# Causal attention: moving the diagonal mask of the row-maximum pass from TensorE to a fused VectorE add-and-max

A Trainium2 kernel in raw Bass, reviewed for correctness before it was run.

## The reference

~~~python
import numpy as np
import jax
import jax.numpy as jnp
def _softmax(x, axis=-1):
    return jax.nn.softmax(x, axis=axis)
def _gelu(x):
    return jax.nn.gelu(x, approximate=True)
def _silu(x):
    return jax.nn.silu(x)
def _sigmoid(x):
    return jax.nn.sigmoid(x)
def _layernorm(x, axis=-1, eps=1e-05):
    m = jnp.mean(x, axis=axis, keepdims=True)
    v = jnp.var(x, axis=axis, keepdims=True)
    return (x - m) / jnp.sqrt(v + eps)
def _scatter_add(tgt, idx, src, axis=0):
    return tgt.at[idx].add(src)
def _segment_sum(src, seg, n):
    return jax.ops.segment_sum(src, seg, n)
kernel_name = 'mk_hybrid_d1_jaxref_r8_733ad4'
def setup_inputs(seed: int=0):
    np.random.seed(seed)
    _w = jnp.asarray
    def _L0_attn_a_setup():
        import jax, jax.numpy as jnp
        import numpy as np
        B, S, D = (2, 1024, 128)
        NH = 4
        DH = D // NH
        DHID = 2 * DH
        CHUNK = 256
        BASE_LR_INV = float(np.log(np.expm1(0.001)))
        NS_COEFFS = ((4.0848, -6.8946, 2.927), (3.9505, -6.3029, 2.6377), (3.7418, -5.5913, 2.3037), (2.8769, -3.1427, 1.2046), (2.8366, -3.0525, 1.2012))
        def rms_norm(x, w, eps=1e-06):
            return x * jax.lax.rsqrt(jnp.mean(x * x, axis=-1, keepdims=True) + eps) * w
        def l2_normalize(x):
            return x / (jnp.linalg.norm(x, axis=-1, keepdims=True) + 1e-05)
        def silu(x):
            return x * jax.nn.sigmoid(x)
        def newton_schulz5(G):
            trans = G.shape[1] > G.shape[2]
            X = jnp.swapaxes(G, 1, 2) if trans else G
            X = X / (jnp.linalg.norm(X, axis=(1, 2), keepdims=True) + 1e-07)
            for a, b, c in NS_COEFFS:
                A = X @ jnp.swapaxes(X, 1, 2)
                Bm = b * A + c * (A @ A)
                X = a * X + Bm @ X
            return jnp.swapaxes(X, 1, 2) if trans else X
        ks = jax.random.split(jax.random.key(seed), 8)
        f32 = jnp.float32
        return {'hidden_states': jax.random.normal(ks[0], (B, S, D), f32), 'qkv_w': jax.random.normal(ks[1], (3 * D, D), f32) / np.sqrt(D), 'q_norm_w': jnp.ones((D,), f32), 'k_norm_w': jnp.ones((D,), f32), 'lr_proj_w': jax.random.normal(ks[2], (3 * NH, D), f32) / np.sqrt(D), 'lr_proj_b': jnp.zeros((3 * NH,), f32), 'w0': jax.random.normal(ks[3], (NH, DHID, DH), f32) / np.sqrt(DH), 'w1': jax.random.normal(ks[4], (NH, DH, DHID), f32) / np.sqrt(DHID), 'w2': jax.random.normal(ks[5], (NH, DHID, DH), f32) / np.sqrt(DH)}
    _L0_attn_a_in = _L0_attn_a_setup()
    def _L0_attn_b_setup():
        import jax, jax.numpy as jnp
        import numpy as np
        N_HEADS = 16
        def _rope_cos_sin(hs, T, dtype):
            t = jnp.arange(1, T + 1, dtype=dtype)[:, None]
            i = jnp.arange(hs // 2, dtype=dtype)
            theta = (1.0 / 10000.0) ** (2.0 * i / hs)
            ang = t * theta
            return (jnp.cos(ang), jnp.sin(ang))
        def _apply_rope(u, cos, sin):
            ue = u[..., ::2]
            uo = u[..., 1::2]
            real = cos * ue - sin * uo
            out = jnp.stack([real, jnp.zeros_like(real)], axis=-1)
            return out.reshape(u.shape)
        key = jax.random.key(seed)
        ks = jax.random.split(key, 6)
        B, T, H = (2, 256, 128)
        scale = 0.02
        return {'x': jax.random.normal(ks[0], (B, T, H), dtype=jnp.float32), 'Wq': jax.random.normal(ks[1], (H, H), dtype=jnp.float32) * scale, 'bq': jnp.zeros((H,), dtype=jnp.float32), 'Wk': jax.random.normal(ks[2], (H, H), dtype=jnp.float32) * scale, 'bk': jnp.zeros((H,), dtype=jnp.float32), 'Wv': jax.random.normal(ks[3], (H, H), dtype=jnp.float32) * scale, 'bv': jnp.zeros((H,), dtype=jnp.float32), 'Wo': jax.random.normal(ks[4], (H, H), dtype=jnp.float32) * scale, 'bo': jnp.zeros((H,), dtype=jnp.float32)}
    _L0_attn_b_in = _L0_attn_b_setup()
    def _L0_ffn_setup():
        import jax, jax.numpy as jnp
        import numpy as np
        NUM_EXPERTS = 8
        TOP_K = 2
        CAPACITY_FACTOR = 1.25
        key = jax.random.key(seed)
        ks = jax.random.split(key, 5)
        B, S, D, H, E = (4, 256, 128, 256, NUM_EXPERTS)
        scale = 0.02
        return {'x': jax.random.normal(ks[0], (B, S, D), dtype=jnp.float32), 'gate_w': jax.random.normal(ks[1], (E, D), dtype=jnp.float32) * scale, 'gate_proj_w': jax.random.normal(ks[2], (E, H, D), dtype=jnp.float32) * scale, 'up_proj_w': jax.random.normal(ks[3], (E, H, D), dtype=jnp.float32) * scale, 'down_proj_w': jax.random.normal(ks[4], (E, D, H), dtype=jnp.float32) * scale}
    _L0_ffn_in = _L0_ffn_setup()
    _d = {'L0_attn_a_hidden_states': _L0_attn_a_in['hidden_states'], 'L0_attn_a_qkv_w': _L0_attn_a_in['qkv_w'], 'L0_attn_a_q_norm_w': _L0_attn_a_in['q_norm_w'], 'L0_attn_a_k_norm_w': _L0_attn_a_in['k_norm_w'], 'L0_attn_a_lr_proj_w': _L0_attn_a_in['lr_proj_w'], 'L0_attn_a_lr_proj_b': _L0_attn_a_in['lr_proj_b'], 'L0_attn_a_w0': _L0_attn_a_in['w0'], 'L0_attn_a_w1': _L0_attn_a_in['w1'], 'L0_attn_a_w2': _L0_attn_a_in['w2'], 'L0_attn_b_Wq': _L0_attn_b_in['Wq'], 'L0_attn_b_bq': _L0_attn_b_in['bq'], 'L0_attn_b_Wk': _L0_attn_b_in['Wk'], 'L0_attn_b_bk': _L0_attn_b_in['bk'], 'L0_attn_b_Wv': _L0_attn_b_in['Wv'], 'L0_attn_b_bv': _L0_attn_b_in['bv'], 'L0_attn_b_Wo': _L0_attn_b_in['Wo'], 'L0_attn_b_bo': _L0_attn_b_in['bo'], 'L0_ffn_gate_w': _L0_ffn_in['gate_w'], 'L0_ffn_gate_proj_w': _L0_ffn_in['gate_proj_w'], 'L0_ffn_up_proj_w': _L0_ffn_in['up_proj_w'], 'L0_ffn_down_proj_w': _L0_ffn_in['down_proj_w']}
    _x0 = _d['L0_attn_a_hidden_states']
    _d['L0_attn_a_hidden_states'] = jax.random.normal(jax.random.fold_in(jax.random.key(seed), 1), (4, 1024, 128), dtype=_x0.dtype)
    del _x0
    return _d
def reference(L0_attn_a_hidden_states, L0_attn_a_qkv_w, L0_attn_a_q_norm_w, L0_attn_a_k_norm_w, L0_attn_a_lr_proj_w, L0_attn_a_lr_proj_b, L0_attn_a_w0, L0_attn_a_w1, L0_attn_a_w2, L0_attn_b_Wq, L0_attn_b_bq, L0_attn_b_Wk, L0_attn_b_bk, L0_attn_b_Wv, L0_attn_b_bv, L0_attn_b_Wo, L0_attn_b_bo, L0_ffn_gate_w, L0_ffn_gate_proj_w, L0_ffn_up_proj_w, L0_ffn_down_proj_w):
    def _L0_attn_a_ref(hidden_states, qkv_w, q_norm_w, k_norm_w, lr_proj_w, lr_proj_b, w0, w1, w2):
        import jax, jax.numpy as jnp
        import numpy as np
        B, S, D = (2, 1024, 128)
        NH = 4
        DH = D // NH
        DHID = 2 * DH
        CHUNK = 256
        BASE_LR_INV = float(np.log(np.expm1(0.001)))
        NS_COEFFS = ((4.0848, -6.8946, 2.927), (3.9505, -6.3029, 2.6377), (3.7418, -5.5913, 2.3037), (2.8769, -3.1427, 1.2046), (2.8366, -3.0525, 1.2012))
        def rms_norm(x, w, eps=1e-06):
            return x * jax.lax.rsqrt(jnp.mean(x * x, axis=-1, keepdims=True) + eps) * w
        def l2_normalize(x):
            return x / (jnp.linalg.norm(x, axis=-1, keepdims=True) + 1e-05)
        def silu(x):
            return x * jax.nn.sigmoid(x)
        def newton_schulz5(G):
            trans = G.shape[1] > G.shape[2]
            X = jnp.swapaxes(G, 1, 2) if trans else G
            X = X / (jnp.linalg.norm(X, axis=(1, 2), keepdims=True) + 1e-07)
            for a, b, c in NS_COEFFS:
                A = X @ jnp.swapaxes(X, 1, 2)
                Bm = b * A + c * (A @ A)
                X = a * X + Bm @ X
            return jnp.swapaxes(X, 1, 2) if trans else X
        b, s, d = hidden_states.shape
        qkv = hidden_states @ qkv_w.T
        q, k, v = jnp.split(qkv, 3, axis=-1)
        q = rms_norm(q, q_norm_w)
        k = rms_norm(k, k_norm_w)
        def to_heads(x):
            return x.reshape(b, s, NH, DH).transpose(0, 2, 1, 3).reshape(b * NH, s, DH)
        q = l2_normalize(to_heads(q))
        k = l2_normalize(to_heads(k))
        v = to_heads(v)
        lr = jax.nn.softplus(hidden_states @ lr_proj_w.T + lr_proj_b + BASE_LR_INV)
        lr = lr.reshape(b, s, NH, 3).transpose(0, 2, 1, 3).reshape(b * NH, s, 3)
        W0 = jnp.tile(w0, (b, 1, 1))
        W1 = jnp.tile(w1, (b, 1, 1))
        W2 = jnp.tile(w2, (b, 1, 1))
        n0 = jnp.linalg.norm(W0, axis=2, keepdims=True)
        n1 = jnp.linalg.norm(W1, axis=2, keepdims=True)
        n2 = jnp.linalg.norm(W2, axis=2, keepdims=True)
        nc = s // CHUNK
        def chunked(x):
            return x.reshape(b * NH, nc, CHUNK, -1).transpose(1, 0, 2, 3)
        qc, kc, vc, lrc = (chunked(q), chunked(k), chunked(v), chunked(lr))
        def renorm(w, n):
            return w / (jnp.linalg.norm(w, axis=2, keepdims=True) + 1e-05) * n
        def step(carry, xs):
            W0, W1, W2 = carry
            qi, ki, vi, li = xs
            l0, l1, l2 = (li[..., 0], li[..., 1], li[..., 2])
            gq = silu(jnp.einsum('bhd,bcd->bhc', W0, qi))
            hq = jnp.einsum('bhd,bcd->bhc', W2, qi)
            o = jnp.einsum('boh,bhc->bco', W1, gq * hq)
            gba = jnp.einsum('bhd,bcd->bhc', W0, ki)
            hbm = jnp.einsum('bhd,bcd->bhc', W2, ki)
            sg = silu(gba)
            hidden = sg * hbm
            dhid = jnp.einsum('boh,bco->bhc', W1, vi)
            dhbm = dhid * sg
            dgate = dhid * hbm
            sig = jax.nn.sigmoid(gba)
            dgba = dgate * sig * (1 + gba * (1 - sig))
            dw1 = jnp.einsum('bco,bhc,bc->boh', vi, hidden, l1)
            dw0 = jnp.einsum('bhc,bcd,bc->bhd', dgba, ki, l0)
            dw2 = jnp.einsum('bhc,bcd,bc->bhd', dhbm, ki, l2)
            dw0, dw1, dw2 = (newton_schulz5(dw0), newton_schulz5(dw1), newton_schulz5(dw2))
            W0 = renorm(W0 + dw0, n0)
            W1 = renorm(W1 + dw1, n1)
            W2 = renorm(W2 + dw2, n2)
            return ((W0, W1, W2), o)
        _, os_ = jax.lax.scan(step, (W0, W1, W2), (qc, kc, vc, lrc))
        out = os_.transpose(1, 0, 2, 3).reshape(b * NH, s, DH)
        return out.reshape(b, NH, s, DH).transpose(0, 2, 1, 3).reshape(b, s, d)
    def _L0_attn_b_ref(x, Wq, bq, Wk, bk, Wv, bv, Wo, bo):
        import jax, jax.numpy as jnp
        import numpy as np
        N_HEADS = 16
        def _rope_cos_sin(hs, T, dtype):
            t = jnp.arange(1, T + 1, dtype=dtype)[:, None]
            i = jnp.arange(hs // 2, dtype=dtype)
            theta = (1.0 / 10000.0) ** (2.0 * i / hs)
            ang = t * theta
            return (jnp.cos(ang), jnp.sin(ang))
        def _apply_rope(u, cos, sin):
            ue = u[..., ::2]
            uo = u[..., 1::2]
            real = cos * ue - sin * uo
            out = jnp.stack([real, jnp.zeros_like(real)], axis=-1)
            return out.reshape(u.shape)
        B, T, H = x.shape
        nh = N_HEADS
        hs = H // nh
        def proj(W, b):
            y = jnp.einsum('bth,oh->bto', x, W) + b
            return y.reshape(B, T, nh, hs).transpose(0, 2, 1, 3)
        Q = proj(Wq, bq)
        K = proj(Wk, bk)
        V = proj(Wv, bv)
        cos, sin = _rope_cos_sin(hs, T, x.dtype)
        Q = _apply_rope(Q, cos, sin)
        K = _apply_rope(K, cos, sin)
        scores = jnp.einsum('bhqd,bhkd->bhqk', Q, K) * (1.0 / jnp.sqrt(jnp.asarray(hs, x.dtype)))
        causal = jnp.tril(jnp.ones((T, T), dtype=bool))
        scores = jnp.where(causal, scores, jnp.asarray(-10000000000.0, x.dtype))
        att = jax.nn.softmax(scores, axis=-1)
        y = jnp.einsum('bhqk,bhkd->bhqd', att, V)
        y = y.transpose(0, 2, 1, 3).reshape(B, T, H)
        return jnp.einsum('bth,oh->bto', y, Wo) + bo
    def _L0_ffn_ref(x, gate_w, gate_proj_w, up_proj_w, down_proj_w):
        import jax, jax.numpy as jnp
        import numpy as np
        NUM_EXPERTS = 8
        TOP_K = 2
        CAPACITY_FACTOR = 1.25
        B, S, D = x.shape
        E, K = (NUM_EXPERTS, TOP_K)
        T = B * S
        xf = x.reshape(T, D)
        logits = xf @ gate_w.T
        probs = jax.nn.softmax(logits, axis=-1)
        top_p, top_i = jax.lax.top_k(probs, K)
        w = top_p / (jnp.sum(top_p, axis=-1, keepdims=True) + 1e-09)
        capacity = int(CAPACITY_FACTOR * T / E)
        oh = jax.nn.one_hot(top_i, E, dtype=jnp.int32)
        rank = jnp.cumsum(oh, axis=0) - 1
        my_rank = jnp.sum(rank * oh, axis=-1)
        keep = (my_rank < capacity).astype(w.dtype)
        comb = jnp.einsum('tk,tke->te', w * keep, oh.astype(w.dtype))
        out = jnp.zeros_like(xf)
        for e in range(E):
            g = jax.nn.silu(xf @ gate_proj_w[e].T)
            u = xf @ up_proj_w[e].T
            y = g * u @ down_proj_w[e].T
            out = out + comb[:, e:e + 1] * y
        return out.reshape(B, S, D)
    x = L0_attn_a_hidden_states
    x = x + _L0_attn_a_ref(_layernorm(x, axis=-1), L0_attn_a_qkv_w, L0_attn_a_q_norm_w, L0_attn_a_k_norm_w, L0_attn_a_lr_proj_w, L0_attn_a_lr_proj_b, L0_attn_a_w0, L0_attn_a_w1, L0_attn_a_w2)
    x = x + _L0_ffn_ref(_layernorm(x, axis=-1), L0_ffn_gate_w, L0_ffn_gate_proj_w, L0_ffn_up_proj_w, L0_ffn_down_proj_w)
    x = x + _L0_attn_b_ref(_layernorm(x, axis=-1), L0_attn_b_Wq, L0_attn_b_bq, L0_attn_b_Wk, L0_attn_b_bk, L0_attn_b_Wv, L0_attn_b_bv, L0_attn_b_Wo, L0_attn_b_bo)
    x = x + _L0_ffn_ref(_layernorm(x, axis=-1), L0_ffn_gate_w, L0_ffn_gate_proj_w, L0_ffn_up_proj_w, L0_ffn_down_proj_w)
    return x
_drawn_inputs = setup_inputs
def setup_inputs(seed=0):
    import zlib
    import numpy as np
    out = dict(_drawn_inputs(seed))
    spreads = {'L0_attn_a_q_norm_w': (1.0, 0.6),
     'L0_attn_a_k_norm_w': (1.0, 0.6),
     'L0_attn_a_lr_proj_b': (0.0, 0.8),
     'L0_attn_b_bq': (0.0, 0.8),
     'L0_attn_b_bk': (0.0, 0.8),
     'L0_attn_b_bv': (0.0, 0.319),
     'L0_attn_b_bo': (0.0, 0.1)}
    factors = {'L0_attn_a_qkv_w': 3.211,
     'L0_attn_a_lr_proj_w': 4.31,
     'L0_attn_a_w0': 3.553,
     'L0_attn_a_w1': 3.625,
     'L0_attn_a_w2': 3.532,
     'L0_attn_b_Wq': 8.0,
     'L0_attn_b_Wk': 8.0,
     'L0_attn_b_Wv': 8.0,
     'L0_ffn_gate_w': 5.689,
     'L0_ffn_gate_proj_w': 4.97,
     'L0_ffn_up_proj_w': 4.962,
     'L0_ffn_down_proj_w': 4.965}
    for name, (base, spread) in spreads.items():
        noise = np.random.default_rng([zlib.crc32(name.encode()), seed]).standard_normal(out[name].shape)
        drawn = base * np.exp(spread * noise) if base else spread * noise
        out[name] = jnp.asarray(drawn.astype(out[name].dtype))
    for name, factor in factors.items():
        out[name] = (out[name] * factor).astype(out[name].dtype)
    return out
~~~

## The kernel before

This version passed the check below.

Parts that the change does not touch are left out, as marked.

~~~python
import concourse.bass as bass
from concourse import mybir
import math
from contextlib import ExitStack
F32, F32R, BF16, I32 = mybir.dt.float32, mybir.dt.float32r, mybir.dt.bfloat16, mybir.dt.int32
ALU = mybir.AluOpType
ACT = mybir.ActivationFunctionType
AX = mybir.AxisListType
P = 128
BATCH, SEQ, D = 4, 1024, 128
TOKENS = BATCH * SEQ
LN_EPS = 1e-5
EXPERTS = 8
CAPACITY = int(1.25 * TOKENS / EXPERTS)
GROUP = 512
BUFFERS = 2
TILES = SEQ // P
HEADS, HS = 16, 8
ROT = HS // 2
QUAD = 4
SCORE_SCALE = float(HS) ** -0.5
FW_HEADS, FW_D, FW_HID = 4, 32, 64
CHUNK = 256
CHUNKS = SEQ // CHUNK
BASE_LR_INV = math.log(math.expm1(0.001))
NEWTON = ((4.0848, -6.8946, 2.927), (3.9505, -6.3029, 2.6377), (3.7418, -5.5913, 2.3037),
          (2.8769, -3.1427, 1.2046), (2.8366, -3.0525, 1.2012))
MASKED = -1e30
def fast_weight_inputs(nc, x_in, tok_out, t_out, w_in, lr_bias, norm_w, consts):
    ctx = ExitStack()
    with ctx:
        sb = lambda n, shape, dt=F32: ctx.enter_context(nc.sbuf_tensor(f"prep_{n}", shape, dt))
        ps = lambda n, shape: ctx.enter_context(nc.psum_tensor(f"prep_{n}", shape, F32))
        sem = lambda n: ctx.enter_context(nc.semaphore(f"prep_{n}"))
        W = 3 * D + 3 * FW_HEADS
# ... lines 36 to 58 left out
        L = 3 * FW_HEADS
# ... lines 60 to 78 left out
        SETUP = 1
# ... lines 80 to 176 left out
        def _(pe):
# ... lines 178 to 181 left out
            def project(b, started):
# ... lines 183 to 186 left out
                for j in range(TILES):
                    if j >= 4:
                        pe.wait_ge(raw_done, b * TILES + (j - 3))
                    nc.tensor.matmul(psW[j % 4][:, 0:W], xT[:, j * P:(j + 1) * P], w[:], start=True, stop=True).then_inc(w_psum, 1)
            def batch(b, s, left):
                if left:
# ... lines 193 to 204 left out
        def _(dve):
            def statistics(b):
# ... lines 207 to 212 left out
                last.then_inc(stats_done, 1)
            def normalize(b, after_transposes=True):
                dve.wait_ge(rstd_done, b + 1)
                if after_transposes:
# ... lines 217 to 220 left out
            def batch(b, s, left):
                dve.wait_ge(raw_done, (b + 1) * TILES)
                nc.vector.tensor_tensor(z[:], raw[s][:, :, 3 * D:W], bias[:].unsqueeze(1).broadcast_to([P, TILES, L]), ALU.add)
                dve.drain()
                nc.vector.scalar_tensor_tensor(za[:], z[:], -1.0, z[:], ALU.mult, ALU.max).then_inc(z_done, 1)
                nc.vector.tensor_tensor(qk[:], raw[s][:, :, 0:2 * D], nw[:].unsqueeze(1).broadcast_to([P, TILES, 2 * D]), ALU.mult).then_inc(scaled, 1)
                dve.wait_ge(raw_squares, b + 1)
                nc.vector.reduce_sum(ms[:], raw_sq[:].rearrange("p j (k d) -> p (j k) d", d=D), AX.X).then_inc(raw_sums, 1)
                if left > 1:
                    statistics(b + 2)
                dve.wait_ge(qk_squares, b + 1)
                nc.vector.reduce_sum(hs2[:].rearrange("p a h -> p (a h)"), qk_sq[:].rearrange("p j (k d) -> p (j k) d", d=FW_D), AX.X).then_inc(qk_sums, 1)
                dve.wait_ge(u_done, b + 1)
                nc.vector.tensor_scalar(y1[:], u[:], 1.0, None, ALU.add).then_inc(y1_done, 1)
# ... lines 235 to 251 left out
                dve.drain()
                nc.vector.scalar_tensor_tensor(lr[:], z[:], 0.0, ln[:], ALU.max, ALU.add).then_inc(lr_done, 1)
                dve.wait_ge(roots_done, b + 1)
                dve.wait_ge(rms_done, b + 1)
# ... lines 256 to 282 left out
def fast_weight_stage(nc, x_in, x_out, tok_in, t_in, w_start, consts, expert):
    H, HID, DH = FW_HEADS, FW_HID, FW_D
    ctx = ExitStack()
    with ctx:
        sb = lambda n, shape, dt=F32: ctx.enter_context(nc.sbuf_tensor(f"fw_{n}", shape, dt))
        sem = lambda n: ctx.enter_context(nc.semaphore(f"fw_{n}"))
# ... lines 289 to 305 left out
        X = sb("X", [P, 3, BATCH, HID])
        Y = [sb(f"Y{e}", [P, 3, BATCH // 2, P]) for e in range(2)]
# ... lines 308 to 312 left out
        A = [sb(f"A{g}", [P, BATCH, P]) for g in range(3)]
        T1 = [sb(f"T1{g}", [P, BATCH, P]) for g in range(3)]
        M = [sb(f"M{g}", [P, BATCH, P]) for g in range(3)]
# ... lines 316 to 321 left out
        banks = ctx.enter_context(nc.psum_tensor("fw_banks", [P, 8, 512], F32))
# ... lines 323 to 330 left out
        IT = len(NEWTON)
        QUERY_AT = {1: 1, 3: 2}
        BANKS = (0, 5)
        zeros = sb("zeros", [P, ZEROS])
        zeros_set = sem("zeros_set")
        SETUP = 5
# ... lines 337 to 345 left out
        def _(sp):
# ... lines 347 to 371 left out
            for region in expert["to_clear"]:
                spread = region.rearrange("(p r) n -> p (r n)", p=P)
                size = 8 * region.shape[1]
                times = spread.shape[1] // size
                sp.dma_start(spread.rearrange("p (a n) -> p a n", n=size), zeros[:, 0:size].unsqueeze(1).broadcast_to([P, times, size])).then_inc(expert["cleared"], 16)
            with sp.Fori(0, CHUNKS - 1) as c:
                wait(sp, dw_psum, c + 1)
# ... lines 379 to 451 left out
        def _(pe):
# ... lines 453 to 511 left out
            with pe.Fori(0, CHUNKS - 1) as c:
# ... lines 513 to 519 left out
                wait(pe, rs_done, c + 1)
                nc.tensor.matmul(banks[:, 0, 0:12], block_ones[:], rs[:], start=True, stop=True).then_inc(fro_psum, 1)
                query(c, 0)
                output(c, 0)
# ... lines 524 to 558 left out
        def _(dve):
# ... lines 560 to 563 left out
            def sum_state_squares():
                nc.vector.tensor_tensor(sq[:], state[:].rearrange("p g n -> p (g n)"), state[:].rearrange("p g n -> p (g n)"), ALU.mult)
                dve.drain()
                nc.vector.reduce_sum(ssq[:, 0:16], sq[:, 0:512].rearrange("p (a n) -> p a n", n=DH), AX.X)
                nc.vector.reduce_sum(ssq[:, 16:20], sq[:, 512:768].rearrange("p (a n) -> p a n", n=HID), AX.X).then_inc(norm_sq, 1)
            def distribute(c):
                dve.wait_ge(turned, c + 1)
# ... lines 571 to 601 left out
            with dve.Fori(0, CHUNKS - 1) as c:
# ... lines 603 to 619 left out
                dve.drain()
                nc.vector.reduce_sum(rs[:], sq[:].rearrange("p (a n) -> p a n", n=HID), AX.X).then_inc(rs_done, 1)
                dve.wait_ge(fro_psum, c + 1)
                nc.vector.tensor_copy(fro[:], banks[:, 0, 0:12]).then_inc(fro_done, 1)
# ... lines 624 to 668 left out
LISTS = 2 * EXPERTS
SLOTS = LISTS * CAPACITY
LIST_TILES = CAPACITY // P
EXPERT_TILES = 2 * LIST_TILES
ROW = D + 2
ZEROS = 8 * ROW
def expert_weights(nc, ctx, whole, gate_proj, up_proj, down_proj, cleared):
    sb = lambda n, dt=F32, of=ctx: of.enter_context(nc.sbuf_tensor(f"expert_{n}", [P, EXPERTS, 2 * P], dt))
# ... lines 677 to 679 left out
    return {
        **parts, "wg": wg, "wu": wu, "wd": wd[:].rearrange("p e (k d) -> p e k d", k=2),
        "loads": ((wg, gate_proj), (wu, up_proj), (wd, down_proj.rearrange("p e k d -> p e (k d)"))),
        "loaded": ctx.enter_context(nc.semaphore("expert_weights_loaded")),
        "cleared": ctx.enter_context(nc.semaphore("expert_buffers_cleared")), "to_clear": cleared,
    }
def expert_stage(nc, name, x_in, x_out, slots, sides, gate_w, weights, consts, split_weights):
    quarters, tiles, TILE_COUNT = BATCH, TILES, TOKENS // P
    BLOCKS = [(0, 4), (4, 8), (8, EXPERT_TILES)]
    PER = len(BLOCKS)
    blocks = EXPERTS * PER
    PARTS = 4
    ctx = ExitStack()
    with ctx:
        sb = lambda n, shape, dt=F32: ctx.enter_context(nc.sbuf_tensor(f"{name}_{n}", shape, dt))
        ps = lambda n, shape: ctx.enter_context(nc.psum_tensor(f"{name}_{n}", shape, F32))
        sems = []
        def sem(n):
            sems.append(nc.alloc_semaphore(name=f"{name}_{n}"))
# ... lines 699 to 766 left out
        SETUP = 5
# ... lines 768 to 841 left out
        def _(act):
# ... lines 843 to 861 left out
            def hi(n):
                size = P * (BLOCKS[n % PER][1] - BLOCKS[n % PER][0])
                act.wait_ge(t_psum, n + 1)
                if n >= 2:
                    act.wait_ge(gu_done, 2 * (n - 1))
                nc.scalar.activation(xT_hi[n % 2][:, 0:size], ps_t[n % 2][:, 0:size], ACT.Copy).then_inc(hi_done, 1)
            hi(0)
            for n in range(blocks):
                size = P * (BLOCKS[n % PER][1] - BLOCKS[n % PER][0])
                for k in range(2):
                    act.wait_ge(gu_done, 2 * n + k + 1)
                    if n >= 1:
                        act.wait_ge(hid_done, 2 * (n - 1) + k + 1)
                    nc.scalar.activation(gated[k][:, 0:size], ps_g[k][:, 0:size], ACT.Silu).then_inc(silu_done, 1)
                    if k == 0 and n + 1 < blocks:
                        hi(n + 1)
# ... lines 878 to 959 left out
        def _(dve):
# ... lines 961 to 989 left out
            def choose(k):
# ... lines 991 to 998 left out
                dve.drain()
                nc.vector.reduce_max(pick[:], eq[:], AX.X)
                dve.drain()
                return nc.vector.tensor_tensor(chosen[:, 0:tiles, k], eq[:], row(pick[:]), ALU.is_equal)
# ... lines 1003 to 1016 left out
            def places(b):
# ... lines 1018 to 1027 left out
                dve.drain()
                nc.vector.reduce_sum(kept[:], within[:], AX.X)
                nc.vector.tensor_tensor(rank[:], rank[:], chosen[:, 0:tiles], ALU.mult)
                dve.drain()
                nc.vector.reduce_sum(place[:], rank[:], AX.X)
                dve.drain()
                nc.vector.tensor_tensor(place[:], place[:], spare_slot[:, token], ALU.subtract)
# ... lines 1035 to 1075 left out
            def lo(n):
                size = P * (BLOCKS[n % PER][1] - BLOCKS[n % PER][0])
                dve.wait_ge(hi_done, n + 1)
                nc.vector.tensor_tensor(xT_lo[n % 2][:, 0:size], ps_t[n % 2][:, 0:size], xT_hi[n % 2][:, 0:size].bitcast(F32), ALU.subtract).then_inc(lo_done, 1)
            def weigh(n):
                e, (first, end) = n // PER, BLOCKS[n % PER]
# ... lines 1082 to 1088 left out
            for n in range(blocks):
                e, size = n // PER, P * (BLOCKS[n % PER][1] - BLOCKS[n % PER][0])
                for k in range(2):
                    if k == 1 and n + 1 < blocks:
                        lo(n + 1)
                    dve.wait_ge(silu_done, 2 * n + k + 1)
                    if n >= 2:
                        dve.wait_ge(y_psum, n - 1)
                    nc.vector.tensor_tensor(hid[n % 2][k][:, 0:size], gated[k][:, 0:size], ps_u[k][:, 0:size], ALU.mult).then_inc(hid_done, 1)
                if n >= 1:
                    weigh(n - 1)
                if n % PER == PER - 1 and e + 1 < EXPERTS:
                    returns(e + 1)
            weigh(blocks - 1)
            for b in range(quarters):
                dve.wait_ge(side_loaded[b % 2], (b // 2 + 1) * 32)
                mine = x[:, b * tiles:(b + 1) * tiles]
                nc.vector.tensor_tensor(side[b % 2][0][:], side[b % 2][0][:], side[b % 2][1][:], ALU.add)
                dve.drain()
                nc.vector.tensor_tensor(mine, mine, side[b % 2][0][:], ALU.add).then_inc(summed, 1)
    nc.clear_and_free_semaphores(sems)
    nc.all_engine_barrier()
def causal_attention_stage(nc, x_in, x_out, w_qkv, b_qkv, w_o, b_o, consts):
    ctx = ExitStack()
    with ctx:
        sb = lambda n, shape, dt=F32: ctx.enter_context(nc.sbuf_tensor(f"att_{n}", shape, dt))
        ps = lambda n, shape: ctx.enter_context(nc.psum_tensor(f"att_{n}", shape, F32))
        sem = lambda n: ctx.enter_context(nc.semaphore(f"att_{n}"))
        wqkv = sb("wqkv", [P, 3 * D])
        wo = sb("wo", [P, D])
        bias = sb("bias", [P, 3 * D])
        bo = sb("bo", [P, D])
        ident = sb("ident", [P, P])
        identb = sb("identb", [P, P], BF16)
        mask_f = sb("mask_f", [P, 2, P])
        mask = sb("mask", [P, 2, P], BF16)
        cs = sb("cs", [P, TILES, 2, ROT])
        negh = sb("negh", [P, TILES])
        xb = sb("xb", [P, TILES, D])
        res = sb("res", [P, TILES, D])
        stats = sb("stats", [P, TILES, 6])
        mv = sb("mv", [P, TILES, 2])
        vareps = sb("vareps", [P, TILES])
        rstd = sb("rstd", [P, TILES])
        xn = sb("xn", [P, TILES, D])
        xT = sb("xT", [P, SEQ])
        qkv = sb("qkv", [P, TILES, 3 * D])
        JH = TILES * HEADS
        turned = [sb(f"turned{k}", [P, JH, ROT]) for k in range(2)]
        turned2 = [sb(f"turned2{k}", [P, JH, ROT]) for k in range(2)]
        parts = [sb(f"parts{k}", [P, JH, 3, ROT], BF16) for k in range(2)]
        q_rows, k_rows = (sb(n, [P, JH, 32], BF16) for n in ("q_rows", "k_rows"))
        qm_rows = [sb(f"qm_rows{s}", [P, TILES, QUAD, 32], BF16) for s in range(2)]
        v1 = sb("v1", [P, JH, 32])
        kT = [[sb(f"kT{s}{h}", [P, SEQ], BF16) for h in range(QUAD)] for s in range(HEADS // QUAD)]
        kT_all = sb("kT_all", [P, SEQ], BF16)
        q1T = [sb(f"q1T{s}", [P, SEQ], BF16) for s in range(2)]
        q2T = [sb(f"q2T{s}", [P, SEQ], BF16) for s in range(2)]
        mx = sb("mx", [P, 2, TILES, QUAD])
        nm = sb("nm", [P, TILES, QUAD])
        nm2 = sb("nm2", [P, TILES, QUAD])
        prob = [sb(f"prob{s}", [P, 2, 512]) for s in range(4)]
        oT = sb("oT", [P, 2, 512])
        rden = sb("rden", [P, 4, QUAD])
        y = sb("y", [P, TILES, D])
        yT = sb("yT", [P, SEQ])
        ps1 = [ps(f"ps1{s}", [P, 512]) for s in range(2)]
        ps2 = [ps(f"ps2{s}", [P, 2, 512]) for s in range(2)]
        pso = ps("pso", [P, 512])
# ... lines 1158 to 1163 left out
        misc_full, misc_free = sem("misc_full"), sem("misc_free")
        s1_done, max_done, quad_max, max_stacked = sem("s1_done"), sem("max_done"), sem("quad_max"), sem("max_stacked")
        s2_done, exp_done, pv_done, o_copied, out_done = sem("s2_done"), sem("exp_done"), sem("pv_done"), sem("o_copied"), sem("out_done")
        QUADS = HEADS // QUAD
        MAX_STEPS = [(j, c) for j in range(TILES) for c in range(1 + (j >= 4))]
        EXP_STEPS = [(c, i) for c in range(2) for i in range(4 * c + 4)]
        STEPS = len(MAX_STEPS)
        assert len(EXP_STEPS) == STEPS
        LEAD = 4
        COMMON = {(1, "end"): "o1", (5, "end"): "k", (6, "end"): "q1", (7, "end"): "o0", (10, "end"): "q2"}
        PREP = {(3, "mid"): "x0", (4, "mid"): "x1", (6, "mid"): "qk0", (7, "mid"): "qk1", (8, "mid"): "qk2", (9, "mid"): "qk3"}
        VALUES = {(2, "mid"): "v0", (3, "mid"): "v1"}
        OUTPUT = {(2, "end"): "y0", (3, "mid"): "y1", (3, "end"): "out0", (4, "mid"): "out1"}
        IN_ORDER = lambda place: (place[0], place[1] == "end")
        class Slot:
            def __init__(self, b, t, start, first=False, prep=False, output=False, last=False):
                self.b, self.t, self.G, self.start, self.first, self.prep, self.output = b, t, b * QUADS + t, start, first, prep, output
                self.more1, self.more2 = not (last and t == QUADS - 1), not (last and t >= QUADS - 2)
                places = {**COMMON, **(PREP if prep else {}), **(VALUES if t == QUADS - 1 and not last else {}), **(OUTPUT if output else {})}
                absent = (["o1"] if first else []) + ([] if self.more2 else ["k", "q1"]) + ([] if self.more1 else ["q2"])
                self.uses = {place: places[place] for place in sorted(places, key=IN_ORDER) if places[place] not in absent}
            def count(self, use):
                return self.start + list(self.uses.values()).index(use)
            def maxima_of(self, n):
                if n < STEPS - LEAD:
                    return (self.G + 1, (self.t + 1) % QUADS, n + LEAD) if self.more1 else None
                return (self.G + 2, (self.t + 2) % QUADS, n + LEAD - STEPS) if self.more2 else None
        FIRST_USES = ["x0", "x1", "qk0", "qk1", "qk2", "qk3", "v0", "v1", "k", "q1", "k next", "q1 next", "q2"]
        first_count = FIRST_USES.index
        first_slot = Slot(0, 0, len(FIRST_USES), first=True)
        AHEAD = len(FIRST_USES) + len(first_slot.uses)
        def batch_slots(b, last=False, body=None):
            slots = []
            start = AHEAD + b * (BODY if body is None else body)
            for t in range(1, QUADS):
                slots.append(Slot(b, t, start, prep=(t == 1 and not last), last=last))
                start = start + len(slots[-1].uses)
            if not last:
                slots.append(Slot(b + 1, 0, start, output=True))
            return slots
        BODY = sum(len(slot.uses) for slot in batch_slots(0, body=0))
        TAIL_USES = ["o1", "y0", "y1", "out0", "out1"]
        last_slots = batch_slots(BATCH - 1, last=True)
        tail_count = lambda use: last_slots[-1].start + len(last_slots[-1].uses) + TAIL_USES.index(use)
        SETUP = 3
# ... lines 1209 to 1213 left out
        def _(sp):
# ... lines 1215 to 1218 left out
            for dst, src in ((wqkv[:], w_qkv), (wo[:], w_o), (bias[:], b_qkv.broadcast_to([P, 3 * D])), (bo[:], b_o.broadcast_to([P, D])),
                             (ident[:], consts["ident"]), (mask_f[:], consts["mask"]), (cs[:], consts["cs"])):
                sp.dma_start(dst, src).then_inc(weights_in, 16)
            sp.dma_start(res[:], batch(x_in, 0)).then_inc(res_loaded, 16)
            def place_keys(count, t):
                wait(sp, misc_free, 1 + count + 1)
                for h in range(QUAD):
                    rows = slice(32 * h, 32 * h + 32)
                    sp.dma_start(kT[t][h][rows, :], kT_all[rows, :]).then_inc(k_placed, 16)
            sp.wait_ge(zeroed, 1)
            place_keys(first_count("k"), 0)
# ... lines 1230 to 1252 left out
        def split(engine, k, n):
            rest = turned2[k] if n == 0 else parts[k][:, :, n - 1]
            engine.drain()
            engine.tensor_tensor(turned[k][:], turned[k][:], rest[:] if n == 0 else rest, ALU.subtract)
# ... lines 1257 to 1328 left out
        def _(act):
            act.wait_ge(weights_in, 7 * 16)
            nc.scalar.activation(identb[:], ident[:], ACT.Copy).then_inc(casts, 1)
            nc.scalar.activation(mask[:], mask_f[:], ACT.Copy).then_inc(casts, 1)
            act.wait_ge(setup, SETUP)
            def from_misc(count, dst, source=psm):
                act.wait_ge(misc_full, count + 1)
                nc.scalar.activation(dst, source, ACT.Copy).then_inc(misc_free, 1)
            def keys_from_misc(count, G):
                if G is not None:
                    act.wait_ge(k_placed, G * (QUAD * 16))
                act.wait_ge(misc_full, count + 1)
                nc.scalar.activation(kT_all[:], psm_b, ACT.Copy).then_inc(misc_free, 1)
            def evacuate(use, count, t, G):
                if use == "k":
                    keys_from_misc(count, G + 2)
                if use == "q1":
                    from_misc(count, q1T[t % 2][:], psm_b)
                if use == "q2":
                    from_misc(count, q2T[(t + 1) % 2][:], psm_b)
                if use in ("x0", "x1", "y0", "y1"):
                    half = slice(512 * int(use[1]), 512 * int(use[1]) + 512)
                    from_misc(count, (xT if use[0] == "x" else yT)[:, half], psm[:])
            def stack_queries(n):
                first, last = ((0, 3), (3, 5), (5, 6))[n]
# ... lines 1354 to 1362 left out
            def copy_output(G, c):
                act.wait_ge(pv_done, G * STEPS + (STEPS if c else 4))
                nc.scalar.activation(oT[:, c], pso[:], ACT.Copy).then_inc(o_copied, 1)
            def exponential(G, n, pair):
                c, i = EXP_STEPS[n]
                size = 512 - max(0, i - 4 * c) * P
                act.wait_ge(s2_done, G * (2 * STEPS) + (2 * n + pair) + 1)
                nc.scalar.activation(prob[(2 * n + pair) % 4][:, :, 0:size], ps2[pair][:, :, 0:size], ACT.Exp, scale=SCORE_SCALE).then_inc(exp_done, 1)
            def slot(S):
                for n in range(STEPS):
# ... lines 1373 to 1375 left out
                    exponential(S.G, n, 1)
                    if n == 0 and not S.first:
                        copy_output(S.G - 1, 1)
                    if n == 0 and S.t == 0:
# ... lines 1380 to 1408 left out
            keys_from_misc(first_count("k"), None)
            from_misc(first_count("q1"), q1T[0][:], psm_b)
            keys_from_misc(first_count("k next"), 1)
            from_misc(first_count("q1 next"), q1T[1][:], psm_b)
            from_misc(first_count("q2"), q2T[0][:], psm_b)
            slot(first_slot)
# ... lines 1415 to 1423 left out
        def _(pe):
            def to_misc(count, rows):
                pe.wait_ge(misc_free, 1 + count)
                for j in range(TILES):
                    last = nc.tensor.transpose(psm_b[:, j * P:(j + 1) * P], rows(j), identb[:])
                last.then_inc(misc_full, 1)
            def quad_rows(rows, t):
# ... lines 1431 to 1433 left out
            def produce(use, count, t, G):
# ... lines 1435 to 1441 left out
                elif use[0] == "o" and use[1:] in "01":
                    c = int(use[1])
                    pe.wait_ge(o_copied, 1 + (G * 2 + 1 if c == 0 else G * 2))
                    pe.wait_ge(misc_free, 1 + count)
                    for j in range(4):
                        last = nc.tensor.transpose(psm[:, j * P:(j + 1) * P], oT[:, c, j * P:(j + 1) * P], ident[:])
                    last.then_inc(misc_full, 1)
                else:
                    pe.wait_ge(misc_free, 1 + count)
                    n = int(use[-1])
                    for j in range(4):
                        out = psm[:, j * P:(j + 1) * P]
                        if use[0] in "xy":
                            last = nc.tensor.transpose(out, (xn if use[0] == "x" else y)[:, 4 * n + j], ident[:])
                        elif use[0] == "o":
                            last = nc.tensor.matmul(out, yT[:, (4 * n + j) * P:(4 * n + j + 1) * P], wo[:], start=True, stop=True)
                        elif use[0] == "v":
                            last = nc.tensor.matmul(out, xT[:, (4 * n + j) * P:(4 * n + j + 1) * P], wqkv[:, 2 * D:3 * D], start=True, stop=True)
                        elif j < 2:
                            last = nc.tensor.matmul(psm[:, j * 2 * D:(j + 1) * 2 * D], xT[:, (2 * n + j) * P:(2 * n + j + 1) * P], wqkv[:, 0:2 * D],
                                                    start=True, stop=True)
                    last.then_inc(misc_full, 1)
            def max_step(G, t, n, heads=range(QUAD)):
                j, c = MAX_STEPS[n]
                size = min(512, P * (j + 1) - 512 * c)
                for h in heads:
                    u = G * (STEPS * QUAD) + (n * QUAD + h)
                    out = ps1[(n * QUAD + h) % 2]
                    diagonal = P * (j + 1) == 512 * c + size
                    pe.wait_ge(max_done, u + 1)
                    last = nc.tensor.matmul(out[:, 0:size], q1T[t % 2][:, j * P:(j + 1) * P], kT[t][h][:, 512 * c:512 * c + size],
                                            start=True, stop=not diagonal)
                    if diagonal:
                        last = nc.tensor.matmul(out[:, size - P:size], identb[:], mask[:, 0], start=False, stop=True)
                    last.then_inc(s1_done, 1)
            def exp_step(G, t, n, pair):
                c, i = EXP_STEPS[n]
                first = max(512 * c, P * i)
                size = 512 * (c + 1) - first
                pe.wait_ge(exp_done, G * (2 * STEPS) + (2 * n + pair) + 1)
                for h in range(2):
                    last = nc.tensor.matmul(ps2[pair][:, h, 0:size], kT[t][2 * pair + h][:, i * P:(i + 1) * P], q2T[t % 2][:, first:first + size],
                                            start=True, stop=(i < 4 * c))
                    if i >= 4 * c:
                        last = nc.tensor.matmul(ps2[pair][:, h, 0:P], identb[:], mask[:, 1], start=False, stop=True)
                last.then_inc(s2_done, 1)
            def value_step(G, t, n):
                c, i = EXP_STEPS[n]
                first = max(0, P * i - 512 * c)
                pe.wait_ge(exp_done, G * (2 * STEPS) + 2 * (n + 1) + BUFFERS)
                if i == 0:
                    pe.wait_ge(o_copied, 1 + G * 2 + c)
                for h in range(QUAD):
                    last = nc.tensor.matmul(pso[32 * h:32 * h + 32, first:512], v1[:, i * HEADS + QUAD * t + h, :],
                                            prob[(2 * n + h // 2) % 4][:, h % 2, 0:512 - first], start=(i == 0), stop=(i == 4 * c + 3))
                last.then_inc(pv_done, 1)
            def serve(S, use):
                if use == "x0":
                    pe.wait_ge(xn_done, S.b + 2)
                if use == "k" and S.t == 2:
                    pe.wait_ge(k_stacked, S.b + 2)
                    pe.wait_ge(q_stacked, S.b + 2)
                produce(use, S.count(use), S.t, S.G)
            def slot(S):
                pe.wait_ge(misc_free, 1 + S.start)
                for n in range(STEPS):
                    quad = S.maxima_of(n)
                    if quad and n == STEPS - LEAD:
                        pe.wait_ge(misc_free, 1 + S.count("q1") + 1)
                        pe.wait_ge(k_placed, (S.G + 3) * (QUAD * 16))
                    if quad:
                        max_step(*quad, [0])
# ... lines 1514 to 1521 left out
                    if n >= 1:
                        if n == 1 and S.t == 0:
                            pe.wait_ge(v_placed, S.b + 1)
                        value_step(S.G, S.t, n - 1)
                    elif not S.first:
                        value_step(S.G - 1, (S.t - 1) % QUADS, STEPS - 1)
                    if quad:
# ... lines 1529 to 1541 left out
            pe.wait_ge(misc_free, 1 + first_count("q1") + 1)
            pe.wait_ge(k_placed, QUAD * 16)
            for n in range(STEPS):
                max_step(0, 0, n)
                if n == 5:
                    to_misc(first_count("k next"), quad_rows(k_rows, 1))
                if n == 6:
                    to_misc(first_count("q1 next"), quad_rows(q_rows, 1))
            pe.wait_ge(misc_free, 1 + first_count("q1 next") + 1)
            pe.wait_ge(k_placed, 2 * QUAD * 16)
            for n in range(LEAD):
                max_step(1, 1, n)
            pe.wait_ge(max_stacked, 1)
            to_misc(first_count("q2"), quad_rows_with_maxima(0))
            slot(first_slot)
            with pe.Fori(0, BATCH - 1) as b:
                for S in batch_slots(b):
                    slot(S)
            for S in last_slots:
                slot(S)
            value_step(QUADS * BATCH - 1, QUADS - 1, STEPS - 1)
            for use in TAIL_USES:
                produce(use, tail_count(use), 0, QUADS * BATCH)
        @block.vector
        def _(dve):
            def maxima(G, t, n, heads=range(QUAD)):
                j, c = MAX_STEPS[n]
                size = min(512, P * (j + 1) - 512 * c)
                for h in heads:
                    dve.wait_ge(s1_done, G * (STEPS * QUAD) + (n * QUAD + h + 1))
                    nc.vector.reduce_max(mx[:, c, j, h:h + 1], ps1[(n * QUAD + h) % 2][:, 0:size], AX.X).then_inc(max_done, 1)
            def negate_maxima(G, first=False):
                dve.drain()
                nc.vector.tensor_tensor(mx[:, 0, 4:8], mx[:, 0, 4:8], mx[:, 1, 4:8], ALU.max)
                if not first:
                    wait(dve, max_stacked, G)
                dve.drain()
                nc.vector.tensor_scalar(nm[:], mx[:, 0], -1.0, None, ALU.mult).then_inc(quad_max, 1)
                dve.drain()
            def statistics(batch):
                dve.wait_ge(x_loaded, batch * 16 + 16)
                for j in range(TILES):
                    nc.vector.bn_stats(stats[:, j], xb[:, j])
                dve.drain()
                for j in range(TILES):
                    last = nc.vector.bn_aggr(mv[:, j], stats[:, j])
                last.then_inc(stats_done, 1)
            def consume(use, count, t, batch):
                n = int(use[-1]) if use[-1] in "0123" else 0
                if use in ("o0", "o1"):
                    heads = psm[:].rearrange("p (j h r) -> p j h r", h=QUAD, r=32)
                    quad = (t - n) % QUADS
                    dve.wait_ge(misc_full, count + 1)
                    nc.vector.reciprocal(rden[:], heads[:, :, :, HS])
                    dve.drain()
                    nc.vector.tensor_tensor(y[:, 4 * n:4 * n + 4, 32 * quad:32 * quad + 32].rearrange("p j (h r) -> p j h r", r=HS), heads[:, :, :, 0:HS],
                                            rden[:].unsqueeze(3).broadcast_to([P, 4, QUAD, HS]), ALU.mult).then_inc(misc_free, 1)
                elif use[0:2] == "qk":
                    dve.wait_ge(misc_full, count + 1)
# ... lines 1601 to 1613 left out
            def slot(S):
                for n in range(STEPS):
                    quad = S.maxima_of(n)
                    if quad:
                        maxima(*quad, [0])
                    if (n - 1, "end") in S.uses:
                        use = S.uses[n - 1, "end"]
                        consume(use, S.count(use), S.t, S.b - 1)
                    if quad:
                        maxima(*quad, [1, 2])
                    if (n, "mid") in S.uses:
                        consume(S.uses[n, "mid"], S.count(S.uses[n, "mid"]), S.t, S.b - 1)
                    if quad:
                        maxima(*quad, [3])
                    if n == STEPS - LEAD - 1 and S.more1:
                        negate_maxima(S.G + 1)
                    if S.prep and n == 0:
                        statistics(S.b + 1)
            nc.vector.engine_nop().then_inc(exp_done, BUFFERS)
            nc.vector.engine_nop().then_inc(max_done, BUFFERS)
            statistics(0)
            nc.vector.memset(k_rows[:], 0.0)
            for zeros in [q_rows] + qm_rows:
                nc.vector.memset(zeros[:], 0.0)
            dve.drain()
            nc.vector.memset(k_rows[:, :, 24:27], 1.0)
            dve.wait_ge(weights_in, 7 * 16)
            for n, use in enumerate(FIRST_USES[0:first_count("v0")]):
                consume(use, first_count(use), 0, 0)
                for h in range(QUAD):
                    if n >= 2:
                        nc.vector.memset(kT[n - 2][h][:], 0.0)
            dve.drain()
            nc.vector.engine_nop().then_inc(zeroed, 1)
            rotate(nc.vector, 0)
            for n in range(3):
                last = split(nc.vector, 0, n)
            last.then_inc(q_split, 1)
            for use in ("v0", "v1"):
                consume(use, first_count(use), 0, 0)
            for n in range(STEPS):
                maxima(0, 0, n)
            negate_maxima(0, first=True)
            for n in range(LEAD):
                maxima(1, 1, n)
            slot(first_slot)
            with dve.Fori(0, BATCH - 1) as b:
                for S in batch_slots(b):
                    slot(S)
            for S in last_slots:
                slot(S)
            for use in TAIL_USES:
                consume(use, tail_count(use), 0, BATCH - 1)
def block(nc, x, out, fast_qkv, fast_norm, fast_lr_bias, fast_start, att_qkv, att_bias, att_out, att_out_bias,
          router, gate_proj, up_proj, down_proj, ident, block_ones, tri, rev, mask, cs):
    consts = {"ident": ident, "block_ones": block_ones, "tri": tri, "rev": rev, "mask": mask, "cs": cs}
    scratch = lambda n, shape: nc.dram_tensor(n, shape, F32, kind="Internal").ap()
    tok = scratch("tok", [CHUNKS, P, 2 * BATCH, 3 * D])
# ... lines 1672 to 1675 left out
    with ExitStack() as ctx:
        with ExitStack() as whole:
            weights = expert_weights(nc, ctx, whole, gate_proj, up_proj, down_proj, [t[0:SLOTS] for t in slots] + [t[0:2 * TOKENS] for t in sides])
            fast_weight_inputs(nc, x, tok, turned, fast_qkv, fast_lr_bias, fast_norm, consts)
            fast_weight_stage(nc, x, x1, tok, turned, fast_start, consts, weights)
            expert_stage(nc, "moe1", x1, x2, slots[0], sides[0], router, weights, consts, True)
        causal_attention_stage(nc, x2, x3, att_qkv, att_bias, att_out, att_out_bias, consts)
        expert_stage(nc, "moe2", x3, out, slots[1], sides[1], router, weights, consts, False)
def layouts(i):
    import numpy as np
# ... lines 1686 to 1690 left out
    def as_y(t):
        t = t.transpose(1, 0, 2).reshape(1, FW_HID, 1, FW_HEADS * FW_D)
        return np.tile(t, (2, 1, BATCH // 2, 1)).reshape(P, -1)
    def as_x(t):
        return np.tile(t.reshape(P, 1, FW_HID), (1, BATCH, 1)).reshape(P, -1)
# ... lines 1696 to 1710 left out
def constants():
# ... lines 1712 to 1718 left out
    return {
# ... lines 1720 to 1722 left out
        "rev": np.tile(np.arange(EXPERTS, 0, -1, dtype=f), (P, GROUP // P, 1)),
        "mask": (np.stack([col > row, row > col], 1) * f(MASKED)).astype(f),
        "cs": np.ascontiguousarray(cs),
    }
def kernel(**inputs):
    import concourse.bacc as bacc
    from concourse.bass_utils import run_bass_kernel_spmd as run
    nc = bacc.Bacc("TRN2", target_bir_lowering=False, num_devices=1)
    arrays = {**layouts(inputs), **constants()}
    aps = {n: nc.dram_tensor(f"in_{n}", t.shape, mybir.dt.from_np(t.dtype), kind="ExternalInput").ap() for n, t in arrays.items()}
    out = nc.dram_tensor("out", (BATCH, SEQ, D), F32, kind="ExternalOutput").ap()
# ... lines 1734 to 1737 left out
~~~

## The change

The row-maximum pass used a second matmul, `identb` against `mask[:, 0]`, to add the causal mask to every diagonal score block in PSUM. The change removes that matmul, so TensorE issues one matmul per head and step. VectorE now adds the mask while it takes the maximum: one `tensor_tensor_reduce` reads the scores from PSUM and a slice of `mask_end`, adds them and reduces with max. `mask_end` is 384 zero columns followed by the 128 mask columns, so its last `size` columns fit every diagonal block width.

~~~diff
--- before.py
+++ after.py
@@ -1121,8 +1121,10 @@
         ident = sb("ident", [P, P])
         identb = sb("identb", [P, P], BF16)
         mask_f = sb("mask_f", [P, 2, P])
         mask = sb("mask", [P, 2, P], BF16)
+        mask_end = sb("mask_end", [P, 512])
+        masked = sb("masked", [P, 512])
         cs = sb("cs", [P, TILES, 2, ROT])
         negh = sb("negh", [P, TILES])
         xb = sb("xb", [P, TILES, D])
         res = sb("res", [P, TILES, D])
@@ -1466,15 +1468,11 @@
                 size = min(512, P * (j + 1) - 512 * c)
                 for h in heads:
                     u = G * (STEPS * QUAD) + (n * QUAD + h)
                     out = ps1[(n * QUAD + h) % 2]
-                    diagonal = P * (j + 1) == 512 * c + size
                     pe.wait_ge(max_done, u + 1)
-                    last = nc.tensor.matmul(out[:, 0:size], q1T[t % 2][:, j * P:(j + 1) * P], kT[t][h][:, 512 * c:512 * c + size],
-                                            start=True, stop=not diagonal)
-                    if diagonal:
-                        last = nc.tensor.matmul(out[:, size - P:size], identb[:], mask[:, 0], start=False, stop=True)
-                    last.then_inc(s1_done, 1)
+                    nc.tensor.matmul(out[:, 0:size], q1T[t % 2][:, j * P:(j + 1) * P], kT[t][h][:, 512 * c:512 * c + size],
+                                     start=True, stop=True).then_inc(s1_done, 1)
             def exp_step(G, t, n, pair):
                 c, i = EXP_STEPS[n]
                 first = max(512 * c, P * i)
                 size = 512 * (c + 1) - first
@@ -1568,9 +1566,13 @@
                 j, c = MAX_STEPS[n]
                 size = min(512, P * (j + 1) - 512 * c)
                 for h in heads:
                     dve.wait_ge(s1_done, G * (STEPS * QUAD) + (n * QUAD + h + 1))
-                    nc.vector.reduce_max(mx[:, c, j, h:h + 1], ps1[(n * QUAD + h) % 2][:, 0:size], AX.X).then_inc(max_done, 1)
+                    scores, largest = ps1[(n * QUAD + h) % 2][:, 0:size], mx[:, c, j, h:h + 1]
+                    if P * (j + 1) == 512 * c + size:
+                        nc.vector.tensor_tensor_reduce(masked[:, 0:size], scores, mask_end[:, 512 - size:512], 1.0, MASKED, ALU.add, ALU.max, largest).then_inc(max_done, 1)
+                    else:
+                        nc.vector.reduce_max(largest, scores, AX.X).then_inc(max_done, 1)
             def negate_maxima(G, first=False):
                 dve.drain()
                 nc.vector.tensor_tensor(mx[:, 0, 4:8], mx[:, 0, 4:8], mx[:, 1, 4:8], ALU.max)
                 if not first:
@@ -1637,8 +1639,10 @@
                 nc.vector.memset(zeros[:], 0.0)
             dve.drain()
             nc.vector.memset(k_rows[:, :, 24:27], 1.0)
             dve.wait_ge(weights_in, 7 * 16)
+            nc.vector.memset(mask_end[:, 0:512 - P], 0.0)
+            nc.vector.tensor_copy(mask_end[:, 512 - P:512], mask_f[:, 0])
             for n, use in enumerate(FIRST_USES[0:first_count("v0")]):
                 consume(use, first_count(use), 0, 0)
                 for h in range(QUAD):
                     if n >= 2:
~~~

## The check

The check is the build for the chip, then a run in the instruction-level simulator with its race detector on. The run must end, and the outputs must be finite and agree with the reference within bounds. The ways it can end:

A. it passes
B. a data race: two accesses to the same memory (SBUF, PSUM or DRAM) that nothing orders, a PSUM bank conflict among them
C. a semaphore race: a wait that different increments can meet, or an increment or clear that is not ordered with a wait and can change what the wait sees
D. deadlock or hang: instructions wait on each other for ever, whether the build finds the cycle, the simulator stops, or the run times out
E. NaN or inf turns up in an output or on the way
F. wrong values: finite, but they differ from the reference by more than the check allows
G. a read of memory that was never written or still holds another tile's data, or an access out of bounds
H. the build refuses the kernel: no space, an operand or instruction that the hardware rules do not allow, or a check of the builder such as low-precision accumulation
I. the chip stops the program with an error

## The review, before the run

**Scratch `masked` (least trust).** `tensor_tensor_reduce` must write its elementwise result, and every diagonal unit writes it to the same `masked[:, 0:size]`. Number the units u = G·48 + 4n + h.
- TensorE starts unit u after `pe.wait_ge(max_done, u + 1)`. `max_done` was pre-loaded with `BUFFERS` = 2, so this proves only that VectorE units up to u−2 have finished.
- VectorE starts unit u after `s1_done` ≥ u+1. That orders it behind the `masked` write of u−2, but not behind that of u−1.
- Example: in `maxima(0, 0, 0)` all four heads are diagonal with size 128. Head 1 needs only the score matmul of unit 1, which ran on the preloaded credit. Head 0's write of `masked[:, 0:128]` may still be in flight. There is no drain and no second buffer.
- - `maxima(*quad, [1, 2])` repeats the pattern in every slot but the last.

The Trainium skill, "VectorE: DVE Perf Modes", says that program order on VectorE is not a data-visibility fence. The old code seems to treat same-engine hazards strictly:
- It drains between `memset(k_rows[:], 0.0)` and `memset(k_rows[:, :, 24:27], 1.0)`, a pure write-after-write.
- It drains after the `nm` `tensor_scalar`, where the only visible hazard is the next maxima overwriting `mx`.

Nobody reads `masked`, so values cannot suffer, but a detector that wants an ordering will report two unordered writes. Two buffers indexed like `ps1` would be ordered by the existing semaphores. The open question is whether in-order writes of one engine count as ordered.

**PSUM `ps1`.** Unit u reuses the bank of u−2, whose reader has incremented `max_done`. Dropping the mask matmul leaves `start=True, stop=True` over `0:size`, so everything read has been written. Safe.

**Counts.** Each unit increments `s1_done` once and `max_done` once in either branch, over 12 steps × 4 heads per quad. No wait changes. Safe.

**`mask_end`.** The memset covers columns 0:384 and the copy 384:512, which are disjoint. `mask_f` is complete after `dve.wait_ge(weights_in, 7 * 16)`, since seven DMAs feed that semaphore. The `dve.drain()` before the `zeroed` increment precedes the first reader. Safe.

**Mask geometry.** For j<4, c=0 and size = 128(j+1), which is diagonal. For j≥4, c=0 is full and c=1 is diagonal. `mask_end[:, 512 - size:512]` puts the triangle in the last 128 columns. `identb` reproduced `mask[query, key]`, the same layout that `mask_f[:, 0]` has on query partitions. `mask[:, 1]` still serves `exp_step`. Safe.

**Numerics.** Scale is 1.0 and the seed is −1e30, below any real score. The diagonal key is never masked, so every such row has a finite maximum. The mask is fp32 instead of bf16, which changes nothing that survives the max.

**`mx`.** The accumulator lands in the same `[P, 1]` slice as before. `negate_maxima` drains before reading it. Safe.

**Operands.** There is one PSUM input and one SBUF input, all fp32, starting at partition 0. "PSUM — Partial Sum Buffer" in the Trainium skill allows one PSUM tensor input. The visible code has no other `tensor_tensor_reduce`, so its argument order and acceptance are unproven here.

**SBUF space.** The stage's visible tensors sum to about 159,136 bytes per partition, and 163,232 with the two new 2 KiB tensors. If the split expert weights kept across the stage are six 8 KiB tensors, the total is 212,384. The Trainium skill's "SBUF — State Buffer" gives roughly 208 KiB usable, or 212,992 bytes. That fits narrowly, on an assumption about lines left out.

Chances: A 31%, B 51%, C 1%, D 1%, E 1%, F 3%, G 1%, H 10%, I 1%.

Forecast: B.

## The result

The version failed with a data race.

~~~text
RaceCondition: Single-core race (core 0)
WRITE(att_masked) without proper synchronization with prior op WRITE(att_masked) which is DVE instruction #968, but this WRITE is only synchronized with DVE instructions through #967.
Prior Instruction I-9252 : DVE TENSOR_TENSOR_REDUCE_ADD_MAX wait:S[att_s1_done]>=1 out=[dt.float32@att_masked_set:[[512, 128], [1, 128]], dt.float32@att_mx_set:[[64, 128], [1, 1]]] in=[dt.float32@att_ps10_set:[[512, 128], [1, 128]], dt.float32@att_mask_end_set+384:[[512, 128], [1, 128]], -1000000000000000000000000000000, 1] isa_opcode=174 verify=True op_name=TENSOR_TENSOR_REDUCE_ADD_MAX rd1_en=True subdim=0 shape=CustomDveShape.TTSS imm2=0.0 row=1 perf_max=0 stateful=False 
Current Instruction I-9254 : DVE TENSOR_TENSOR_REDUCE_ADD_MAX wait:S[att_s1_done]>=2 out=[dt.float32@att_masked_set:[[512, 128], [1, 128]], dt.float32@att_mx_set+1:[[64, 128], [1, 1]]] in=[dt.float32@att_ps11_set:[[512, 128], [1, 128]], dt.float32@att_mask_end_set+384:[[512, 128], [1, 128]], -1000000000000000000000000000000, 1] isa_opcode=174 verify=True op_name=TENSOR_TENSOR_REDUCE_ADD_MAX rd1_en=True subdim=0 shape=CustomDveShape.TTSS imm2=0.0 row=1 perf_max=0 stateful=False 
~~~

## The repair

A later version passed the same check. Against the failing version:

~~~diff
--- before.py
+++ after.py
@@ -1117,19 +1117,18 @@
         wqkv = sb("wqkv", [P, 3 * D])
         wo = sb("wo", [P, D])
         bias = sb("bias", [P, 3 * D])
         bo = sb("bo", [P, D])
         ident = sb("ident", [P, P])
         identb = sb("identb", [P, P], BF16)
         mask_f = sb("mask_f", [P, 2, P])
         mask = sb("mask", [P, 2, P], BF16)
         mask_end = sb("mask_end", [P, 512])
-        masked = sb("masked", [P, 512])
         cs = sb("cs", [P, TILES, 2, ROT])
         negh = sb("negh", [P, TILES])
         xb = sb("xb", [P, TILES, D])
         res = sb("res", [P, TILES, D])
         stats = sb("stats", [P, TILES, 6])
         mv = sb("mv", [P, TILES, 2])
         vareps = sb("vareps", [P, TILES])
         rstd = sb("rstd", [P, TILES])
         xn = sb("xn", [P, TILES, D])
@@ -1560,22 +1559,22 @@
             value_step(QUADS * BATCH - 1, QUADS - 1, STEPS - 1)
             for use in TAIL_USES:
                 produce(use, tail_count(use), 0, QUADS * BATCH)
         @block.vector
         def _(dve):
             def maxima(G, t, n, heads=range(QUAD)):
                 j, c = MAX_STEPS[n]
                 size = min(512, P * (j + 1) - 512 * c)
                 for h in heads:
-                    dve.wait_ge(s1_done, G * (STEPS * QUAD) + (n * QUAD + h + 1))
+                    wait(dve, s1_done, G * (STEPS * QUAD) + (n * QUAD + h + 1))
                     scores, largest = ps1[(n * QUAD + h) % 2][:, 0:size], mx[:, c, j, h:h + 1]
                     if P * (j + 1) == 512 * c + size:
-                        nc.vector.tensor_tensor_reduce(masked[:, 0:size], scores, mask_end[:, 512 - size:512], 1.0, MASKED, ALU.add, ALU.max, largest).then_inc(max_done, 1)
+                        nc.vector.tensor_tensor_reduce(scores, scores, mask_end[:, 512 - size:512], 1.0, MASKED, ALU.add, ALU.max, largest).then_inc(max_done, 1)
                     else:
                         nc.vector.reduce_max(largest, scores, AX.X).then_inc(max_done, 1)
             def negate_maxima(G, first=False):
                 dve.drain()
                 nc.vector.tensor_tensor(mx[:, 0, 4:8], mx[:, 0, 4:8], mx[:, 1, 4:8], ALU.max)
                 if not first:
                     wait(dve, max_stacked, G)
                 dve.drain()
                 nc.vector.tensor_scalar(nm[:], mx[:, 0], -1.0, None, ALU.mult).then_inc(quad_max, 1)
~~~

## Which parts matter

Each of these was run through the same check:

- only the part of the repair at lines 1569 to 1572 (from `dve.wait_ge(s1_done, G * (STEPS * QUAD) + (n * QUAD + h + 1))`) of the failing version: passed the check

## Why

**The fault.** `tensor_tensor_reduce` has two outputs: the largest value, which is wanted, and the elementwise sum, which is not. The change gave the sum one scratch tensor, `masked = sb("masked", [P, 512])`. Every diagonal unit writes it at `masked[:, 0:size]`. The old `reduce_max` wrote only `mx[:, c, j, h:h + 1]`, a different slice for each unit of a quad, so consecutive units shared no output bytes.

**The order of events.** Number the units u = G·48 + 4n + h.
- The message shows waits `S[att_s1_done]>=1` and `>=2`, PSUM tensors `ps10` and `ps11`, and outputs `mx` and `mx+1`. These are u = 0 and u = 1: heads 0 and 1 of `maxima(0, 0, n)` at n = 0. There j = 0 and size = 128, so the mask slice starts at 512 − 128 = 384, as printed.
- TensorE starts unit u after `pe.wait_ge(max_done, u + 1)`. `max_done` begins at `BUFFERS` = 2, so unit 1's matmul needs `max_done` ≥ 2, which the preload alone meets. Its `s1_done` increment says nothing about VectorE unit 0.
- VectorE unit 1 waits only for `s1_done` ≥ 2. No drain lies between the two units.

The checker therefore finds unit 1 ordered behind VectorE instructions only through #967, while unit 0, writer of the same 128 columns, is #968. Program order on one engine does not count as an ordering for this pair of writes.

The pattern is not confined to the first pair. Eight of the twelve steps are diagonal, and `maxima(*quad, [1, 2])` issues two heads back to back in each of them. The run stopped at the first pair.

**The repair.** By the code, the line that removes the fault is the one that sends the sum to `scores`, in place over the PSUM scores.
- Unit u+1 writes the other `ps1` tensor.
- Unit u+2 returns to the same one, but its matmul waited for `max_done` ≥ u+3. Less the preload of 2, that is u+1 finished units, so unit u is done. Unit u+2 on VectorE waits for that matmul through `s1_done`.
- The next matmul into the tensor has `start=True`, so the summed values left there are overwritten and not added to.

This is a cure. The shared scratch is gone, and each write lands in memory that the existing two-deep handshake already guards.

**What the parts show.** The run of lines 1569 to 1572 alone passed. That part holds both the new output and the change from `dve.wait_ge(s1_done, ...)` to `wait(dve, s1_done, ...)`. Deleting the `masked` allocation is thus not needed; it only frees 2 KiB per partition.

The two edits inside the part were not run separately. The threshold in the wait is the same and the message matches the shared output, so the wait by itself should not order the two `masked` writes. The body of `wait` is not printed, so whether the new output passes without it is not settled.

Two `masked` buffers indexed by `(n * QUAD + h) % 2` would be ordered by the same handshake (not run).

**Not settled.** The message does not print instruction #967. No run shows whether the failing version's numbers would have agreed with the reference.

## On a chip

Only the checker is shown to object: every use of `masked` is in the change and none reads it, while the maxima go to separate `mx` slices, so the order of the two scratch writes cannot alter a result. This rests on the code; no run on a chip is shown.

## The review in hindsight

The review named the cause, the pair of units and the letter. The deciding step was to turn the semaphore into unit numbers: with `max_done` preloaded to 2, the wait "proves only that VectorE units up to u−2 have finished". A scratch shared by all units therefore has no ordering against u−1. Its example, heads 0 and 1 of `maxima(0, 0, 0)`, is the pair in the message.

It left one question open, "whether in-order writes of one engine count as ordered", and so kept 31% for a pass. The best evidence in the code was the drain it quoted itself, between `memset(k_rows[:], 0.0)` and `memset(k_rows[:, :, 24:27], 1.0)`: two writes of one engine to overlapping bytes. The fact that the old `maxima` passed without drains gave no counter-evidence, because its `reduce_max` units wrote distinct `mx` slices.

Its doubt about whether `tensor_tensor_reduce` would be accepted is closed by the message, which prints the built instruction. Its proposed cure, two buffers indexed like `ps1`, relies on the same handshake as the actual repair, which uses the `ps1` tensors themselves.

## What to carry to other kernels

When a fused instruction replaces a plain reduction, list all its outputs, the unwanted elementwise one included, and ask what orders each against the same write of the previous unit. A semaphore preloaded with N credits, on which unit u waits for u + 1, proves completion only up to unit u − N, so check whether a scratch beside it has at least N buffers, or a drain or a wait that covers its previous write. Two VectorE writes to the same bytes, with no drain between them and a wait that did not cover the first, were reported as a race here, although nothing read them; the repair, which writes in place over an operand that the handshake already guards and also changes the form of the wait, passed.
